# A change to a kernel

A Trainium2 kernel in raw Bass. Each change is traced through the code before it is run; then its result is given, and at the end why.

## The inputs

From the reference program:

~~~python
kernel_name = 'mk_recurrent_d1_jaxref_r8_95ae8a'
_drawn_inputs = setup_inputs
def setup_inputs(seed: int=0):
    np.random.seed(seed)
    _w = jnp.asarray
    def _L0_attn_setup():
        import jax, jax.numpy as jnp
        import numpy as np
        D_MODEL, N_HEADS, LATENT, ROPE = (512, 128, 64, 64)
        HEAD_DIM = D_MODEL // N_HEADS
        B, S = (2, 128)
        key = jax.random.key(seed)
        ks = jax.random.split(key, 9)
        def w(k, i, o):
            return jax.random.normal(k, (i, o), dtype=jnp.float32) * (1.0 / np.sqrt(i))
        return {'x': jax.random.normal(ks[0], (B, S, D_MODEL), dtype=jnp.float32), 'Wq_down': w(ks[1], D_MODEL, LATENT), 'Wq_up': w(ks[2], LATENT, N_HEADS * HEAD_DIM), 'Wq_rope': w(ks[3], D_MODEL, N_HEADS * ROPE), 'Wkv_down': w(ks[4], D_MODEL, LATENT), 'Wk_up': w(ks[5], LATENT, N_HEADS * HEAD_DIM), 'Wv_up': w(ks[6], LATENT, N_HEADS * HEAD_DIM), 'Wk_rope': w(ks[7], D_MODEL, ROPE), 'Wo': w(ks[8], N_HEADS * HEAD_DIM, D_MODEL)}
    _L0_attn_in = _L0_attn_setup()
    def _L0_ffn_setup():
        import jax, jax.numpy as jnp
        import numpy as np
        LORA_SCALING = 1.0 / 2.0
        def _qlora_linear(x, wq, A, B):
            w = jnp.tile(wq, (1, 4))
            base = x @ w.T
            lora = x @ A.T @ B.T
            return base + lora * LORA_SCALING
        key = jax.random.key(seed)
        ks = jax.random.split(key, 10)
        d, h, r = (512, 1376, 2)
        return {'x': jax.random.normal(ks[0], (16, 1, d), dtype=jnp.float32), 'w1q': jax.random.normal(ks[1], (h, d // 4), dtype=jnp.float32) * 0.02, 'a1': jax.random.normal(ks[2], (r, d), dtype=jnp.float32) * 0.02, 'b1': jax.random.normal(ks[3], (h, r), dtype=jnp.float32) * 0.02, 'w3q': jax.random.normal(ks[4], (h, d // 4), dtype=jnp.float32) * 0.02, 'a3': jax.random.normal(ks[5], (r, d), dtype=jnp.float32) * 0.02, 'b3': jax.random.normal(ks[6], (h, r), dtype=jnp.float32) * 0.02, 'w2q': jax.random.normal(ks[7], (d, h // 4), dtype=jnp.float32) * 0.02, 'a2': jax.random.normal(ks[8], (r, h), dtype=jnp.float32) * 0.02, 'b2': jax.random.normal(ks[9], (d, r), dtype=jnp.float32) * 0.02}
    _L0_ffn_in = _L0_ffn_setup()
    _d = {'L0_attn_x': _L0_attn_in['x'], 'L0_attn_Wq_down': _L0_attn_in['Wq_down'], 'L0_attn_Wq_up': _L0_attn_in['Wq_up'], 'L0_attn_Wq_rope': _L0_attn_in['Wq_rope'], 'L0_attn_Wkv_down': _L0_attn_in['Wkv_down'], 'L0_attn_Wk_up': _L0_attn_in['Wk_up'], 'L0_attn_Wv_up': _L0_attn_in['Wv_up'], 'L0_attn_Wk_rope': _L0_attn_in['Wk_rope'], 'L0_attn_Wo': _L0_attn_in['Wo'], 'L0_ffn_w1q': _L0_ffn_in['w1q'], 'L0_ffn_a1': _L0_ffn_in['a1'], 'L0_ffn_b1': _L0_ffn_in['b1'], 'L0_ffn_w3q': _L0_ffn_in['w3q'], 'L0_ffn_a3': _L0_ffn_in['a3'], 'L0_ffn_b3': _L0_ffn_in['b3'], 'L0_ffn_w2q': _L0_ffn_in['w2q'], 'L0_ffn_a2': _L0_ffn_in['a2'], 'L0_ffn_b2': _L0_ffn_in['b2']}
    _x0 = _d['L0_attn_x']
    _d['L0_attn_x'] = jax.random.normal(jax.random.fold_in(jax.random.key(seed), 1), (8, 256, 512), dtype=_x0.dtype)
    del _x0
    return _d
def setup_inputs(seed=0):
    import zlib
    import numpy as np
    out = dict(_drawn_inputs(seed))
    spreads = {}
    factors = {}
    for name, (base, spread) in spreads.items():
        noise = np.random.default_rng([zlib.crc32(name.encode()), seed]).standard_normal(out[name].shape)
        drawn = base * np.exp(spread * noise) if base else spread * noise
        out[name] = jnp.asarray(drawn.astype(out[name].dtype))
    for name, factor in factors.items():
        out[name] = (out[name] * factor).astype(out[name].dtype)
    return out
~~~

## The kernel

This version passes the check below. Parts that the changes do not touch are left out, as marked.

~~~python
import concourse.bass as bass
from concourse import mybir
from contextlib import ExitStack
F32 = mybir.dt.float32
F32R = mybir.dt.float32r
ALU = mybir.AluOpType
ACT = mybir.ActivationFunctionType
AX = mybir.AxisListType
B, S, D = 8, 256, 512
T = B * S
H, HD, LAT, ROPE = 128, 4, 64, 64
KD = D // 128
GH, SH = 16, 4
G, NS = H // GH, GH // SH
PH = 2
G2 = H // (PH * NS)
NBP = B // 2
NT = G2 * NBP
# ... lines 19 to 24 left out
NC = T // CH
NE = 13
NST = 6
# ... lines 28 to 30 left out
def region(nc, offset, *tensors):
    ctx = ExitStack()
    with ctx:
        if offset:
            ctx.enter_context(nc.sbuf_tensor(f"below_{tensors[0][0]}", [128, offset // 4], F32))
        return [ctx.enter_context(nc.sbuf_tensor(name, shape, dt)) for name, shape, dt in tensors]
# ... lines 37 to 45 left out
class AttentionSemaphores:
    def __init__(self, sem, ct_lo, w_ready):
        self.ct_lo, self.w_ready = ct_lo, w_ready
        self.proj_done = sem("proj_done")
        self.ct_in = [sem(f"ct_in{s}") for s in range(NS)]
        self.st_done = sem("st_done")
        self.av_done = sem("av_done")
        self.o_evac = sem("o_evac")
        self.o_stored = sem("o_stored")
        self.k_ready = sem("k_ready")
        self.ql_done = sem("ql_done")
def hold(eng, passed, semaphore, value):
    eng.wait_ge(semaphore, value)
    eng.sem_inc(passed, 1)
def wait(eng, semaphore, value):
    if not (isinstance(value, int) and value <= 0):
        eng.wait_ge(semaphore, value)
def load_w(sp, w_stage, wq_rope, g, s, w_staged):
    sp.dma_start(w_stage[:, s % 2, :, :],
                 wq_rope[bass.ds(g // 2, 1), s].rearrange("o p (k a n) -> (o p) k a n", k=KD, a=2)
                 [:, :, bass.ds(g % 2, 1), :].rearrange("p k a n -> p k (a n)")).then_inc(w_staged[s % 2], 16)
def tiles_stored(eng, stored, tiles):
    for i in range(NST):
        uses = [u // NST + 1 for u in tiles if u % NST == i]
        if uses:
            eng.wait_ge(stored[i], 16 * max(uses))
def load_c(sp, c_dram, c_in, g, bp, c_loaded):
    for a in range(2):
        sp.dma_start(c_in[64 + 32 * a:96 + 32 * a, :],
                     c_dram[a, bass.ds(32 * g, 32), bp * CH:(bp + 1) * CH]).then_inc(c_loaded, 16)
def load_attention(sp, o_dram, dst, n, c, loaded):
    for kt in range(KD):
        sp.dma_start(dst[:, kt, :],
                     o_dram[4 * kt:4 * kt + 4, :, bass.ds(c * CH, CH)]
                     .rearrange("g (e r) n -> (g e) r n", e=PH)[:, 16 * n:16 * n + 16, :]).then_inc(loaded, 16)
def attn_ffn_layer(nc, x, wq_down, wq_up, wq_rope, wkv_down, wk_up, wv_up, wk_rope, wo,
                   w1qT, a1T, b1T, w3qT, a3T, b3T, w2qT, a2T, b2T, out):
    v_dram = nc.dram_tensor("v_scratch", [T, H * HD], F32, kind="Internal").ap()
    c_dram = nc.dram_tensor("c_scratch", [2, H * HD, T], F32, kind="Internal").ap()
    s_dram = nc.dram_tensor("s_scratch", [128, T], F32, kind="Internal").ap()
    o_dram = nc.dram_tensor("o_scratch", [G2, 64, T], F32, kind="Internal").ap()
# ... lines 87 to 90 left out
    with top:
        def sb(ctx, name, shape, dt=F32):
            return ctx.enter_context(nc.sbuf_tensor(name, shape, dt))
        def sem(name):
            return top.enter_context(nc.semaphore(name))
        passed = sem("passed")
        stored = [sem(f"tile_stored{i}") for i in range(NST)]
        c_loaded = sem("c_loaded")
        ct_hi = sem("ct_hi")
        ct_lo = sem("ct_lo")
        ct_copy = sem("ct_copy")
        w_staged = [sem(f"w_staged{s}") for s in range(2)]
        w_hi = sem("w_hi")
        w_ready = sem("w_ready")
        pre = PreambleSemaphores(sem)
        at_sems = AttentionSemaphores(sem, ct_lo, w_ready)
# ... lines 107 to 110 left out
        with room:
# ... lines 112 to 119 left out
            ident = sb(room, "ident", [128, 128])
# ... lines 121 to 123 left out
            first = project_inputs(nc, sb, sem, passed, x_tok, wq_down, wkv_down, wk_rope, a1T, a3T, wv_up, wq_up, wk_up, v_dram, c_dram, s_dram,
                           xh, xl, kc, krlh, c_in, ident, w_stage, wh, wl, wq_rope, w_staged, w_hi, w_ready, probs, stage,
                           stored, c_loaded, ct_hi, ct_lo, ct_copy, lora_raw, pre, mk, xn_even, xs_sum)
            parts = attention(nc, sb, sem, at_sems, passed, xh, xl, kc, krlh, c_in, probs, w_stage, wh, wl, wq_rope,
                              w_staged, w_hi, w_ready, ident, v_dram, c_dram, o_dram, stored, c_loaded, ct_hi, ct_lo,
                              ct_copy, pre, *first[5:])
        ends = finish(nc, sb, at_sems, passed, sem, x_tok, xh, xl, parts[5], lora_raw, mk, ident, stored, s_dram, o_dram, r_dram, wo, w1qT, b1T, w3qT,
# ... lines 131 to 133 left out
        def _(sp):
            head, tail, rest = ends[0]
            first[0](sp, parts[6])
# ... lines 137 to 139 left out
        def _(pool):
            head, tail, rest = ends[1]
            first[1](pool)
# ... lines 143 to 145 left out
        def _(act):
            head, tail, rest = ends[2]
            first[2](act)
# ... lines 149 to 151 left out
        def _(dve):
            head, tail, rest = ends[3]
            first[3](dve)
# ... lines 155 to 157 left out
        def _(pe):
            head, tail, rest = ends[4]
            first[4](pe)
            parts[4](pe, head, tail)
            rest(pe)
def project_inputs(nc, sb, sem, passed, x_tok, wq_down, wkv_down, wk_rope, a1T, a3T, wv_up, wq_up, wk_up, v_dram, c_dram, s_dram,
                   xh, xl, kc, krlh, c_in, ident, w_stage, wh, wl, wq_rope, w_staged, w_hi, w_ready, probs, stage,
                   stored, c_loaded, ct_hi, ct_lo, ct_copy, lora_raw, pre, mk, xn_even, xs_sum):
# ... lines 166 to 168 left out
    ctx = ExitStack()
    with ctx:
# ... lines 171 to 186 left out
        ev = [ctx.enter_context(nc.psum_tensor(f"ev{i}", [128, 512], F32)) for i in range(4)]
        tp = [ctx.enter_context(nc.psum_tensor(f"tp{i}", [128, 512], F32)) for i in range(2)]
# ... lines 189 to 215 left out
        def by_vector(u):
            return u % NE in (1, 3, 5, 7) if u // NE == NC - 1 else u % NE in (3, 8)
        def bank(u):
            return u % NE % 4
        def wait_tile(eng, u):
            done = sum(by_vector(v) == by_vector(u) for v in range(u + 1))
            eng.wait_ge(dve_tiles if by_vector(u) else act_tiles, done)
# ... lines 223 to 226 left out
        def store_tile(sp, c, n):
            i, u = n % NTL, c * NE + n
            wait_tile(sp, u)
            tile = stage[:, u % NST, :]
            if n < 2 * NTL:
                sp.dma_start(c_dram[n // NTL, 128 * i:128 * i + 128, c * CH:(c + 1) * CH],
                             tile).then_inc(stored[u % NST], 16)
            elif n == NE - 1:
                sp.dma_start(s_dram[:, c * CH:(c + 1) * CH], tile).then_inc(stored[u % NST], 16)
            else:
                sp.dma_start(v_dram[c * CH + 128 * i:c * CH + 128 * i + 128, :], tile).then_inc(stored[u % NST], 16)
        def empty_tile(act, u):
            act.wait_ge(ev_done, u + 1)
            if u >= NST:
                act.wait_ge(stored[u % NST], 16 * (u // NST))
            nc.scalar.activation(stage[:, u % NST, :], ev[u % NE % 4][:, :], ACT.Copy).then_inc(act_tiles, 1)
        def sync(sp, first_content):
# ... lines 244 to 260 left out
            for c in range(NC):
                sp.wait_ge(pre.krh_done, c + 1)
                sp.dma_start(krlh[64:128, c * CH:(c + 1) * CH].bitcast(F32),
                             krh[:, c * CH:(c + 1) * CH].bitcast(F32)).then_inc(pre.krh_copied, 16)
                for n in range(NE if c + 1 < NC else LATE[1][0]):
                    store_tile(sp, c, n)
                    if c == NC - 1 and n == 3:
                        first_content(sp)
                if c < 2:
                    sp.wait_ge(w_ready, c + 1)
                    load_w(sp, w_stage, wq_rope, 0, c + 2, w_staged)
                if c == 0:
                    tiles_stored(sp, stored, range(2 * NTL))
                    load_c(sp, c_dram, c_in, 0, 0, c_loaded)
        def gpsimd(pool):
            def blocks_summed(c):
                pool.wait_ge(pre.xn_ready, (c + 1) * NTL)
                wait(pool, ev_done, (c - 1) * NE)
# ... lines 279 to 284 left out
            nc.gpsimd.memset(ident[:, :], 0.0).then_inc(zeroed, 1)
            pool.wait_ge(zeroed, 1)
            nc.gpsimd.affine_select(out=ident[:, :], in_=ident[:, :], compare_op=ALU.not_equal, fill=1.0,
                                    base=0, pattern=[[-1, 128]], channel_multiplier=1).then_inc(pre.ident_ready, 1)
            pool.wait_ge(pre.ident_ready, 1)
# ... lines 290 to 297 left out
            pool.wait_ge(pre.xn_ready, NTL)
# ... lines 299 to 307 left out
            for s in range(NS):
# ... lines 309 to 311 left out
                nc.gpsimd.tensor_tensor(wl[:, s], w_stage[:, s % 2], wh[:, s], ALU.subtract).then_inc(w_ready, 1)
                if s in (1, 2):
                    blocks_summed(s)
            pool.wait_ge(w_ready, NS)
            pool.wait_ge(ct_hi, 1)
            c = kc[64:128, :].rearrange("p (i n) -> p i n", i=4)
            for i in (1, 3):
                nc.gpsimd.tensor_copy(c[:, i, :], c[:, 0, :]).then_inc(ct_copy, 1)
            pool.wait_ge(ct_copy, 2)
# ... lines 321 to 323 left out
        def scalar(act):
            def hi_transposed(c, i):
                act.wait_ge(transposed, c * NTL + i + 1)
                nc.scalar.activation(xh[:, :, c * CH + i * 128:c * CH + i * 128 + 128],
                                     tp[i % 2][:, :].rearrange("p (k n) -> p k n", k=KD),
                                     ACT.Copy).then_inc(xh_done, 1)
# ... lines 330 to 333 left out
            def chunk(c):
                xs = slice(c * CH, (c + 1) * CH)
                act.wait_ge(c_done, c + 1)
                wait(act, ev_done, c * NE)
                nc.scalar.activation(cs[0:64, 0, :], cp[0:64, :], ACT.Copy).then_inc(c_hi, 1)
                nc.scalar.activation(cs[64:128, 1, :], cp[64:128, :], ACT.Copy).then_inc(c_hi, 1)
                act.wait_ge(pre.kr_done, c + 1)
                nc.scalar.activation(krh[:, xs], kp[0:64, :], ACT.Copy).then_inc(pre.krh_done, 1)
                nc.scalar.activation(lora_raw[:, xs], kp[64:128, :], ACT.Copy).then_inc(pre.lora_raw_done, 1)
                for n in range(NE if c + 1 < NC else LATE[1][0]):
                    u = c * NE + n
                    if n % 2 == 1 and n < 2 * NTL and c + 1 < NC:
                        hi_transposed(c + 1, n // 2)
                    if not by_vector(u):
                        empty_tile(act, u)
            root(0)
            act.wait_ge(small_loaded, 48)
            nc.scalar.activation(wsh[:, :, 0:128], ws[:, :, 0:128], ACT.Copy).then_inc(ws_hi, 1)
            for i in range(NTL):
                hi_transposed(0, i)
                if i == 1:
                    act.wait_ge(a_copied, 6)
                    nc.scalar.activation(wsh[:, :, 128:256], ws[:, :, 128:256], ACT.Copy).then_inc(ws_hi, 1)
            act.wait_ge(up_loaded, 96)
            for a in range(2):
                for j in range(2):
                    nc.scalar.activation(by_group(uph, a, j), by_launch(up_raw, a, j), ACT.Copy).then_inc(up_hi, 1)
            nc.scalar.activation(vh[:, :], up_raw[:, 2, :], ACT.Copy).then_inc(up_hi, 1)
            root(1)
            for c in range(NC):
# ... lines 364 to 366 left out
                if c == 1:
                    act.wait_ge(c_loaded, 32)
                    nc.scalar.activation(kc[64:128, 0:CH], c_in[64:128, :], ACT.Copy).then_inc(ct_hi, 1)
        def vector(dve):
# ... lines 371 to 375 left out
            def statistics(c):
                lo, hi = c * NTL, (c + 1) * NTL
                ts = slice(lo, hi)
                for i in range(lo, hi):
# ... lines 380 to 383 left out
                    last = nc.vector.bn_stats(stats[:, i, :], x_in[:, i, :])
                link(last)
                for i in range(lo, hi):
                    last = nc.vector.bn_aggr(mv[:, i, :], stats[:, i, :])
                link(last)
# ... lines 389 to 395 left out
            def normalise(c):
                for i in range(NTL):
# ... lines 398 to 401 left out
                    nc.vector.tensor_scalar(xn[c % 2][:, i, :], x_in[:, n, :], mv[:, n, 0:1], rs[:, 3, n:n + 1],
                                            ALU.subtract, ALU.mult).then_inc(pre.xn_ready, 1)
# ... lines 404 to 408 left out
            def chunk(c):
# ... lines 410 to 416 left out
                dve.wait_ge(pre.krh_done, c + 1)
                nc.vector.tensor_tensor(krlh[0:64, xs], kp[0:64, :], krh[:, xs], ALU.subtract).then_inc(pre.krl_done, 1)
                for n in range(NE if c + 1 < NC else LATE[1][0]):
                    u = c * NE + n
                    if n % 2 == 1 and n < 2 * NTL and c + 1 < NC:
                        lo_transposed(c + 1, n // 2)
                    if by_vector(u):
                        dve.wait_ge(ev_done, u + 1)
                        if u >= NST:
                            dve.wait_ge(stored[u % NST], 16 * (u // NST))
# ... lines 427 to 429 left out
            dve.wait_ge(pre.ident_ready, 1)
            for n, (lo, hi, scale) in enumerate(((8, 12, 1.0), (4, 8, 0.5), (4, 6, 1.0), (2, 4, 0.5))):
                nc.vector.tensor_reduce(mk[:, 2 * n:2 * n + 1],
                                        ident[:, :].rearrange("p (j c) -> p j c", j=4)[:, :, lo:hi],
# ... lines 434 to 446 left out
            for c in range(NC):
                chunk(c)
                if c == 1:
                    dve.wait_ge(ct_hi, 1)
                    nc.vector.tensor_tensor(kc[64:128, 2 * CH:3 * CH], c_in[64:128, :], kc[64:128, 0:CH],
                                            ALU.subtract).then_inc(ct_lo, 1)
        def raise_up(pe, c, n):
            a, i = n // NTL, slice((n % NTL) * 128, (n % NTL) * 128 + 128)
            u = c * NE + n
# ... lines 456 to 461 left out
            elif n == NE - 1:
                pe.wait_ge(xs_step, 3 * (c + 1))
                for i in range(NTL):
                    last = nc.tensor.transpose(ev[n % 4][:, 128 * i:128 * i + 128], xs_sum[:, c % 2, i, :], ident[:, :])
                last.then_inc(ev_done, 1)
# ... lines 467 to 470 left out
        def tensor(pe):
            def transpose(c, i):
                pe.wait_ge(pre.xn_ready, c * NTL + i + 1)
                wait(pe, xl_done, c * NTL + i - 1)
                for k in range(KD):
                    last = nc.tensor.transpose(tp[i % 2][:, k * 128:(k + 1) * 128],
                                               xn[c % 2][:, i, k * 128:(k + 1) * 128], ident[:, :])
                last.then_inc(transposed, 1)
            def project(c, dst, lo, done):
# ... lines 480 to 485 left out
                for k in range(KD):
                    last = nc.tensor.matmul(dst[:, :], wsl[:, k, lo:lo + 128], xh[:, k, xs],
                                            start=False, stop=(k == KD - 1))
                last.then_inc(done, 1)
            pe.wait_ge(pre.ident_ready, 1)
            for i in range(NTL):
                transpose(0, i)
            for c in range(NC):
# ... lines 494 to 497 left out
                wait(pe, pre.krl_done, c)
                wait(pe, pre.lora_raw_done, c)
                pe.wait_ge(ws_hi, 2)
                project(c, kp, 128, pre.kr_done)
                pe.wait_ge(c_lo, 2 * c + 2)
                if c == 0:
                    pe.wait_ge(up_lo, 5)
                for n in range(NE if c + 1 < NC else LATE[1][0]):
# ... lines 506 to 514 stand in the diff
    with ctx:
        slot1 = sb(ctx, "slot1", [128, NS, PH, 2, S], F32R)
        slot2 = sb(ctx, "slot2", [128, NS, PH, 2, S], F32R)
        k1 = sb(ctx, "k1", [128, NS, 2, S], F32R)
# ... lines 519 to 526 stand in the diff
        krh = kc[0:64, :]
        st = ctx.enter_context(nc.psum_tensor("st", [128, 2, 2, PH * S], F32))
        sx = ctx.enter_context(nc.psum_tensor("sx", [128, 2, 512], F32))
        pj = ctx.enter_context(nc.psum_tensor("pj", [128, 2 * S], F32))
        ob = ctx.enter_context(nc.psum_tensor("ob", [128, 2, S], F32))
        slot_zeroed = sem("slot_zeroed")
        k1_filled = sem("k1_filled")
        vx_filled = sem("vx_filled")
        proj_done = at_sems.proj_done
        qh_done = sem("qh_done")
        ql_done = at_sems.ql_done
        s2_done = sem("s2_done")
        k_ready = at_sems.k_ready
# ... lines 540 to 546 stand in the diff
        exp_done = sem("exp_done")
        v_loaded = sem("v_loaded")
        vx_ready = sem("vx_ready")
        av_done = at_sems.av_done
        o_evac = at_sems.o_evac
        o_stored = at_sems.o_stored
        class At:
            def __init__(self, g, first, last):
                self.g, self.first, self.last = g, first, last
            def live(self, k):
                return (k >= 0 or not self.first) and (k < STEPS or not self.last)
            def step(self, k):
                return self.g * STEPS + k
            def turn(self, k):
                return self.g * NBP + k // NS
        def groups(eng, body, head, tail):
            at = At(0, True, False)
            for k in range(STEPS):
                body(at, k)
                head(eng, k)
            with eng.Fori(1, G2 - 1) as g:
                at = At(g, False, False)
                for k in range(STEPS):
                    body(at, k)
            at = At(G2 - 1, False, True)
            for k in range(STEPS + 7):
                body(at, k)
                tail(eng, k)
        def load_content(sp, at, k):
            s, u = k % NS, at.step(k)
            c = content[(k // NS) % 2]
            if not at.live(k - NS):
                sp.wait_ge(slot_zeroed, s + 1)
                sp.wait_ge(k1_filled, s + 1)
            if k > 1 or not at.first:
                hold(sp, passed, k_ready, u + 1)
            if s == 0:
                hold(sp, passed, ct_hi, at.turn(k) + 1)
                hold(sp, passed, ct_lo, at.turn(k) + 1)
                hold(sp, passed, ct_copy, 2 * at.turn(k) + 2)
            sp.dma_start(k1[64:KC, s, :, :].bitcast(F32),
                         c[32 + 8 * s:40 + 8 * s, 0:3, :].bitcast(F32)).then_inc(ct_in[s], 16)
            for e in range(PH):
                r = 64 + 12 * e
                sp.dma_start(slot1[r:r + 12, s, e, :, :].bitcast(F32),
                             c[8 * s + 4 * e:8 * s + 4 * e + 4, 1:4, :].bitcast(F32)).then_inc(ct_in[s], 16)
        def first_content(sp):
            for k in range(2):
                load_content(sp, At(0, True, False), k)
# ... lines 596 to 604 stand in the diff
                    hold(sp, passed, vx_ready, at.step(k) - NS)
                if at.first:
                    tiles_stored(sp, stored, range(NE * bp + 8, NE * bp + 12))
                sp.dma_start(v_it[:, bp % 2, :, :],
                             v_dram[bp * CH:(bp + 1) * CH, bass.ds(at.g * (PH * NS * HD), PH * NS * HD)]
                             .rearrange("(n p) d -> p n d", p=128)).then_inc(v_loaded, 16)
            def next_content(at, k):
                bp = (k // NS + 1) % NBP
                if at.first and bp:
                    tiles_stored(sp, stored, range(NE * bp, NE * bp + 8))
                load_c(sp, c_dram, c_in, at.g if bp else at.g + 1, bp, c_loaded)
            def store_o(at, k):
                bp = (k // NS) % NBP
                g = at.g if k >= 0 else at.g - 1
                hold(sp, passed, o_evac, at.turn(k) + 1)
                for h in range(2):
                    b = 2 * bp + h
                    sp.dma_start(o_dram[bass.ds(g, 1), :, b * S:(b + 1) * S].rearrange("a p n -> (a p) n"),
                                 o_sb[64 * h:64 * h + 64, :]).then_inc(o_stored, 16)
            def stage_w(g, s, ready):
                hold(sp, passed, w_ready, ready)
                load_w(sp, w_stage, wq_rope, g, s, w_staged)
            def body(at, k):
                if k % 2 and at.live(k - 3) and not (at.last and k > STEPS):
                    max_rows(at, k - 3)
                if at.live(k) and k < STEPS:
                    if k > 1 or not at.first:
                        load_content(sp, at, k)
                    if k % NS == 0:
                        load_v(at, k)
                        if at.live(k + NS):
                            next_content(at, k)
                if at.first:
                    for n in LATE.get(k, ()):
                        store_tile(sp, NC - 1, n)
                if at.last and k > STEPS:
                    if k in (STEPS + 1, STEPS + 6):
                        store_o(at, k - 6 if k == STEPS + 1 else k - 7)
                elif k % NS == 2 and at.live(k - 7):
                    store_o(at, k - 7)
                if not at.last:
# ... lines 646 to 650 left out
        def gpsimd(pool, head, tail):
            def pads(s):
                nc.gpsimd.memset(k1[64:96, s].bitcast(F32), -1.0).then_inc(k1_filled, 1)
                nc.gpsimd.memset(slot1[64:96, s].bitcast(F32), 0.0).then_inc(slot_zeroed, 1)
            def body(at, k):
                s, u = k % NS, at.step(k)
                if at.live(k) and k < STEPS:
                    bp = k // NS
                    if at.live(k - NS):
                        hold(pool, passed, st_done, 2 * u - 6)
                    nc.gpsimd.tensor_copy(k1[0:64, s, :, :].rearrange("p a n -> p (a n)"),
                                          krh[:, bp * CH:(bp + 1) * CH]).then_inc(k_ready, 1)
                    if at.first and k < 2:
# ... lines 664 to 667 left out
                    if s == 2 and at.live(k + 2):
                        hold(pool, passed, k_ready, u + 1)
                        copies(k // NS + 1, at.turn(k) + 1)
                        hold(pool, passed, ct_copy, 2 * at.turn(k) + 4)
                if at.live(k - 4) and k - 4 < STEPS:
                    kk = k - 4
                    if at.live(kk - NS):
                        hold(pool, passed, av_done, u - 7)
                    elif kk == 0:
                        pool.wait_ge(vx_filled, NS + 1)
                    if s == 0:
                        hold(pool, passed, v_loaded, 16 * (at.turn(kk) + 1))
# ... lines 680 to 683 left out
                if k in (13, 14, 15) and not at.last:
                    refill(at.g + 1, k - 13)
                if k == 0 and not at.first:
                    refill(at.g, 3)
            def copies(parity, t):
                c = content[parity % 2]
                hold(pool, passed, ct_hi, t + 1)
                for i in (1, 3):
                    nc.gpsimd.tensor_copy(c[:, i, :], c[:, 0, :]).then_inc(ct_copy, 1)
# ... lines 693 to 698 stand in the diff
                nc.gpsimd.memset(vx[:, s, :, :, 16 + 4 * s:20 + 4 * s], 1.0).then_inc(vx_filled, 1)
            pool.wait_ge(vx_filled, NS + 1)
            pool.wait_ge(pre.kr_done, NC)
            pool.wait_ge(pre.xn_ready, T // 128)
            for s in range(2):
                pads(s)
            pool.wait_ge(slot_zeroed, 2)
            pool.wait_ge(k1_filled, 2)
            pool.wait_ge(pre.krh_done, NC)
            groups(pool, body, head, tail)
        def scalar(act, head, tail):
            def content_hi(parity, t):
                act.wait_ge(c_loaded, 32 * (t + 1))
                nc.scalar.activation(content[parity % 2][:, 0, :], c_in[64:128, :], ACT.Copy).then_inc(ct_hi, 1)
            def body(at, k):
                s = k % NS
                if at.live(k - 1) and k <= STEPS:
                    act.wait_ge(proj_done, at.step(k))
                    if at.first and k <= NS:
                        act.wait_ge(slot_zeroed, k)
                    for e in range(PH):
                        nc.scalar.activation(slot1[0:64, (k - 1) % NS, e, :, :],
                                             pj[64 * e:64 * e + 64, :].rearrange("p (a n) -> p a n", a=2),
                                             ACT.Copy).then_inc(qh_done, 1)
                if at.first and k == 1:
                    nc.scalar.activation(warm[:, :], ident[:, 0:8], ACT.Exp)
                if at.first:
                    for n in LATE.get(k, ()):
                        empty_tile(act, (NC - 1) * NE + n)
                if s == 1 and at.live(k - 6):
                    act.wait_ge(av_done, at.step(k) - 5)
# ... lines 730 to 743 stand in the diff
                    exponentials(at, k - 4, 1)
                if k % 2 == 0 and at.live(k - 3) and k - 3 < STEPS:
                    exponentials(at, k - 3, 0)
                if s == 2 and k < STEPS and at.live(k + 2):
                    content_hi(k // NS + 1, at.turn(k) + 1)
                if k in (13, 14, 15) and not at.last:
                    refill(at.g + 1, k - 13)
                if k == 0 and not at.first:
                    refill(at.g, 3)
            def exponentials(at, k, kt):
                v = at.step(k)
                if kt == 0 and at.live(k - NS):
# ... lines 756 to 758 left out
            def refill(g, s):
                act.wait_ge(w_staged[s % 2], 32 * g + 16 * (s // 2) + 16)
                nc.scalar.activation(wh[:, s], w_stage[:, s % 2], ACT.Copy).then_inc(w_hi, 1)
            groups(act, body, head, tail)
        def vector(dve, head, tail):
            def content_lo(parity, t):
                c = content[parity % 2]
                dve.wait_ge(ct_hi, t + 1)
# ... lines 767 to 779 stand in the diff
                        dve.wait_ge(qh_done, 2 * at.step(k) + e - 1)
# ... lines 781 to 786 stand in the diff
                if k % NS == 2 and k < STEPS and at.live(k + 2):
                    content_lo(k // NS + 1, at.turn(k) + 1)
            groups(dve, body, head, tail)
        def tensor(pe, head, tail):
            def values(at, k, steps=1):
                s, v = k % NS, at.step(k)
                if steps:
                    pe.wait_ge(exp_done, 2 * (v + steps))
                    pe.wait_ge(vx_ready, v + steps)
                if at.first and k == 0:
                    pe.wait_ge(vx_filled, NS + 1)
                if s == 0:
                    if at.live(k - NS):
                        pe.wait_ge(o_evac, at.turn(k))
                for kt in range(2):
                    for h in range(2):
                        for e in range(PH):
                            j = 32 * (PH * h + e)
                            last = nc.tensor.matmul(ob[j:j + 32, 0, :], vx[:, s, 2 * h + kt, e, :],
                                                    probs[:, s, kt, h, e * S:(e + 1) * S],
# ... lines 807 to 815 stand in the diff
                if kt == 0 and k % 2 == 0:
# ... lines 817 to 822 stand in the diff
                for h in range(2):
                    ks = (b + h) * S + kt * 128
                    for n, (kk, q, n_rows) in enumerate(((k1[0:KC + 1, s, h, kt * 128:kt * 128 + 128], slot1, KC + 1),
                                                         (krlh[:, ks:ks + 128], slot2, 128))):
                        last = nc.tensor.matmul(st[:, kt, h, :].rearrange("p (e n) -> p e n", e=PH), kk,
                                                q[0:n_rows, s, :, h, :], start=(n == 0), stop=(n == 1))
                last.then_inc(st_done, 1)
            def row_scores(at, k, half):
                s, v = k % NS, at.step(k)
                if at.live(k - 1) or half:
                    pe.wait_ge(red_done, 2 * v + half)
                if not half:
                    pe.wait_ge(qh_done, 2 * v + 2)
# ... lines 836 to 843 stand in the diff
                                                slot1[0:KC, s, half, h, qt * 128:qt * 128 + 128], k1[0:KC, s, h, :],
                                                start=True, stop=True)
                last.then_inc(smax_done, 1)
            def project(at, k):
                s, v = k % NS, at.step(k)
                ts = slice((k // NS) * CH, (k // NS + 1) * CH)
                if k < NS:
                    pe.wait_ge(w_ready, NS * at.g + s + 1)
                if at.live(k - 1):
                    pe.wait_ge(ql_done, 2 * v)
                for c in range(KD):
                    for n, (w, xx) in enumerate(((wh, xh), (wh, xl), (wl, xh))):
                        last = nc.tensor.matmul(pj[:, :], w[:, s, c, :], xx[:, c, ts],
                                                start=(c == 0 and n == 0), stop=(c == KD - 1 and n == 2))
                last.then_inc(proj_done, 1)
            def body(at, k):
                if at.first:
                    for n in LATE.get(k, ()):
                        raise_up(pe, NC - 1, n)
                ending = at.last and k in (STEPS + 1, STEPS + 2, STEPS + 3)
                if k % 2 and not ending:
# ... lines 865 to 872 stand in the diff
                    if k % 2 == 0:
                        scores(at, k - 4, 0)
                    scores(at, k - 4, 1)
                if at.live(k - 1) and k <= STEPS:
                    row_scores(at, k - 1, 0)
                if k % 2 == 0 and at.live(k - 3) and k - 3 < STEPS:
                    scores(at, k - 3, 0)
                if k < STEPS:
                    project(at, k)
                if at.last and k == STEPS:
                    for v in (k - 6, k - 5):
# ... lines 884 to 891 stand in the diff
           w2qT, a2T, b2T, out_tok):
    NR = len(FR)
    NI = CH // 128
    MT = 11
    LR = 4 * RANK + 4
    PIECE = (32, 32, FR[2] - 64)
    x_raw, = region(nc, 32768, ("x_raw", [128, KD, T], F32))
    a2, = region(nc, 3 * T * 4 + 3 * CH * 4, ("a2", [128, NR, 4, 32], F32))
# ... lines 900 to 920 left out
    with banks:
        up1, ap0, ap1, yp0, gp1, up0, gp0, zp = [
            banks.enter_context(nc.psum_tensor(name, [128, CH], F32))
# ... lines 924 to 982 left out
    def ending(c):
# ... lines 984 to 986 left out
    def load_den(sp, c):
        sp.dma_start(den1[int(c == 1)][:, :], o_dram[:, :, c * CH:(c + 1) * CH].rearrange("g (e n s r) t -> (g e) n s r t", e=PH, n=2, r=HD)
# ... lines 989 to 995 left out
    def load_num(sp, c):
        for kt in range(KD):
            sp.dma_start(num[:, kt, :],
                         o_dram[4 * kt:4 * kt + 4, :, c * CH:(c + 1) * CH]
                         .rearrange("g (e r) n -> (g e) r n", e=PH)[:, 0:16, :]).then_inc(num_loaded, 16)
    def sync_head(sp, k):
        if k == 5:
            tiles_stored(sp, stored, range(NC * NE))
# ... lines 1004 to 1007 left out
    def sync_tail(sp, k):
# ... lines 1009 to 1029 left out
        if k == 12:
            sp.wait_ge(at_sems.ct_lo, NT)
            sp.wait_ge(at_sems.o_stored, 32 * (NT - 3))
            load_den(sp, 0)
        if k == 13:
            sp.wait_ge(at_sems.proj_done, projected(11))
            sp.dma_start(wo_raw, wo.rearrange("(k p) n -> p k n", p=128)).then_inc(wo_loaded, 16)
        if k == 16:
            sp.wait_ge(at_sems.proj_done, projected(15))
            load_num(sp, 0)
            for landed in at_sems.ct_in:
                sp.wait_ge(landed, 48 * NT)
            sp.dma_start(lora[64:128, :].bitcast(F32), lora[0:64, :].bitcast(F32)).then_inc(lora_copied, 16)
            sp.wait_ge(at_sems.k_ready, NS * NT)
            sp.wait_ge(at_sems.o_stored, 32 * (NT - 2))
# ... lines 1045 to 1063 left out
    def sync_rest(sp):
# ... lines 1065 to 1087 left out
        sp.wait_ge(at_sems.av_done, NS * NT)
        sp.wait_ge(at_sems.o_stored, 32 * NT)
# ... lines 1090 to 1093 left out
    def pool_tail(pool, k):
        if k == 1:
            pool.wait_ge(at_sems.w_ready, NS * G2)
            nc.gpsimd.memset(b13_raw[:, :], 0.0).then_inc(b_zero, 1)
        if k in (4, 8):
            w = k // 4 - 1
            pool.wait_ge(at_sems.proj_done, projected(4 * w + 3))
# ... lines 1101 to 1105 left out
        if k == 16:
            pool.wait_ge(at_sems.proj_done, projected(15))
            nc.gpsimd.memset(a2[:, :, :, :], 0.0).then_inc(ab2_zero, 1)
            nc.gpsimd.memset(b2_raw, 0.0).then_inc(ab2_zero, 1)
    def pool_rest(pool):
# ... lines 1111 to 1115 left out
        def chunk(c):
            for i in range(NI):
                if c + 1 < NC:
                    normalise(c + 1, i)
                if ending(c) and i == NI - 1:
# ... lines 1121 to 1132 left out
    def act_head(act, k):
        if k in (3, 6, 9, 12):
            c = k // 3 - 1
            wait(act, lora_done, c)
            nc.scalar.activation(lora_hi[:, :], lora_raw[:, c * CH:(c + 1) * CH], ACT.Copy).then_inc(lora_hi_done, 1)
        if k in (7, 10, 13, 15):
            c = (7, 10, 13, 15).index(k)
            act.wait_ge(s_loaded[c], 16)
            nc.scalar.activation(sh[:, c * CH:(c + 1) * CH], s_raw[:, c * CH:(c + 1) * CH], ACT.Copy).then_inc(sh_done, 1)
    def act_tail(act, k):
        if k in (9, 13, 15):
# ... lines 1144 to 1146 left out
            nc.scalar.activation(b13_hi[:, :], b13_raw[:, 256 * i:256 * i + 256], ACT.Copy, scale=0.5).then_inc(b_hi_done, 1)
        if k in (8, 12):
            w = k // 4 - 2
            act.wait_ge(w13_loaded[w], 48)
            for j in (0, 2):
                nc.scalar.activation(weight(xh, w)[:, j:j + 2, :], weight(x_raw, w)[:, j:j + 2, :],
                                     ACT.Copy).then_inc(w13_hi, 1)
        if k in (15, 16):
            j = 2 * (k - 15)
            act.wait_ge(wo_loaded, 16)
            nc.scalar.activation(woh[:, j:j + 2, :], wo_raw[:, j:j + 2, :], ACT.Copy).then_inc(wo_hi, 1)
        if k == 20:
            nc.scalar.activation(spare[:, :], mk[:, :], ACT.Silu)
    def act_rest(act):
        def hi_part(c, r):
# ... lines 1162 to 1165 left out
            nc.scalar.activation(hh[0:n, r, :], hsum[0:n, 1, :], ACT.Copy).then_inc(hh_done, 1)
        def weights_hi(m):
            if m == 3:
                act.wait_ge(w2_loaded, 32)
                nc.scalar.activation(w2h[:, 0:2, :], w2_raw[:, 0:2, :], ACT.Copy).then_inc(w2_hi, 1)
                nc.scalar.activation(w2h[0:FR[2], 2, :], w2_raw[0:FR[2], 2, :], ACT.Copy).then_inc(w2_hi, 1)
            if m == 6:
                act.wait_ge(b2_loaded, 16 * 12)
                nc.scalar.activation(zh[:, :], b2_raw, ACT.Copy, scale=0.5).then_inc(b2_hi, 1)
        def chunk(c):
            for m in range(MT):
# ... lines 1177 to 1188 left out
                if 0 <= kt < KD:
# ... lines 1190 to 1192 left out
                    nc.scalar.activation(oh[:, kt, :], num[:, kt, :], ACT.Copy).then_inc(oh_done, 1)
# ... lines 1194 to 1199 left out
            nc.scalar.activation(zh[:, :], zp[:, :], ACT.Copy).then_inc(zh_done, 1)
# ... lines 1201 to 1251 left out
    def vector_rest(dve):
# ... lines 1253 to 1259 left out
        def add_block(c, r, j):
            n = FR[r]
            step = (c * NR + r) * 3 + j
            dve.wait_ge(hid_done, c * MT + min(4 * r + j, MT - 1) + 1)
            if j > 1:
                dve.wait_ge(hs_step, step - 1)
# ... lines 1266 to 1276 left out
        def chunk(c):
# ... lines 1278 to 1312 left out
            for i in range(NI):
# ... lines 1314 to 1321 left out
                if ending(c) and i == NI - 1:
# ... lines 1323 to 1328 left out
    def wide(pe, c, m):
        cs = slice(c * CH, (c + 1) * CH)
        r, j = m // 4, m % 4
        for w, (dst, done) in enumerate(((gp, gate_done), (up, up_done))):
            wide_h, wide_l = (x[:, j, w * CH + 128 * r:w * CH + 128 * r + 128] for x in (xh, xl))
            nc.tensor.matmul(dst[m % 2][:, :], wide_h, sh[:, cs], start=(m % 2 == 0), stop=False)
            nc.tensor.matmul(dst[m % 2][:, :], wide_h, sl[:, cs], start=False, stop=False)
            last = nc.tensor.matmul(dst[m % 2][:, :], wide_l, sh[:, cs], start=False, stop=(m % 2 == 1))
            if m % 2:
                last.then_inc(done, 1)
    def tensor_tail(pe, k):
        if k == 17:
            pe.wait_ge(w13_lo, 4)
            pe.wait_ge(sl_done, NC)
            pe.wait_ge(at_sems.ql_done, 2 * NS * NT)
            wide(pe, 0, 0)
    def tensor_rest(pe):
        def chunk(c):
            cs = slice(c * CH, (c + 1) * CH)
            banks = (gp, gate_done), (up, up_done)
            def narrow(m):
                r, j = m // 4, m % 4
                for w, (dst, done) in enumerate(banks):
                    row = 32 * (2 * w + j % 2)
                    lo = 384 * (j // 2) + 128 * r
                    last = nc.tensor.matmul(dst[m % 2][:, :], b13[row:row + LR, lo:lo + 128], lora[row:row + LR, cs],
                                            start=(m % 2 == 1), stop=(m % 2 == 0), tile_position=(row, 0))
                    if m % 2 == 0:
                        last.then_inc(done, 1)
# ... lines 1358 to 1362 left out
            def low_rank(r):
                n = FR[r]
                pe.wait_ge(hid_done, c * MT + min(4 * r + 4, MT))
                if r == 0:
                    wait(pe, g_done, c * NI)
                    if starting(c):
                        pe.wait_ge(a2_done, 2)
                        pe.wait_ge(at_sems.o_evac, NT)
                for j in range(4):
                    last = nc.tensor.matmul(zp[32 * j:32 * j + 32, :], a2[0:n, r, j, :], hid[0:n, r % 2, j, :],
                                            start=(r == 0), stop=(r == NR - 1), tile_position=(0, 32 * j))
                last.then_inc(zmm_done, 1)
            def attn_out(i):
# ... lines 1376 to 1381 left out
                for k in range(KD):
                    for n, (o, w) in enumerate(((oh, woh), (oh, wol), (ol, woh))):
                        last = nc.tensor.matmul(ap[i % 2][:, :], o[:, k, i * 128:(i + 1) * 128], w[:, k, :],
                                                start=(k == 0 and n == 0), stop=(k == KD - 1 and n == 2))
                last.then_inc(a_done, 1)
# ... lines 1387 to 1407 left out
            for i in range(NI):
# ... lines 1409 to 1419 left out
                if 1 <= i < NI - 1 and not (ending(c) and i == NI - 2):
                    attn_out(i + 1)
                if ending(c) and i == NI - 1:
# ... lines 1423 to 1462 left out
~~~

## The check

Each version is built for the chip and then run in the instruction-level simulator with its race detector on. The run must end, and the outputs must be finite and agree with the reference within bounds. A version can fail by a data race, a semaphore race, a deadlock, NaN or inf, wrong values, a read of memory that it has not written, or a refusal by the build. The simulator fills memory that was never written with NaN and refuses most reads of bytes that still belong to an earlier tile.

## Change 1, to the kernel above

~~~diff
--- before.py
+++ after.py
@@ -506,9 +506,9 @@
                     if n % 2 == 1 and n < 2 * NTL and c + 1 < NC:
                         transpose(c + 1, n // 2)
                     raise_up(pe, c, n)
-        return sync, gpsimd, scalar, vector, tensor, store_tile, empty_tile, raise_up
+        return sync, gpsimd, scalar, vector, tensor, store_tile, empty_tile, raise_up, wait_tile
 def attention(nc, sb, sem, at_sems, passed, xh, xl, kc, krlh, c_in, probs, w_stage, wh, wl, wq_rope, w_staged, w_hi,
-              w_ready, ident, v_dram, c_dram, o_dram, stored, c_loaded, ct_hi, ct_lo, ct_copy, pre, store_tile, empty_tile, raise_up):
+              w_ready, ident, v_dram, c_dram, o_dram, stored, c_loaded, ct_hi, ct_lo, ct_copy, pre, store_tile, empty_tile, raise_up, wait_tile):
     KC = 64 + 3 * HD * PH
     STEPS = NBP * NS
     ctx = ExitStack()
@@ -519,8 +519,8 @@
         kx = sb(ctx, "kx", [128, T], F32R)
         v_it = sb(ctx, "v_it", [128, 2, 4, PH * NS * HD])
         vx = sb(ctx, "vx", [128, NS, 4, PH, 32])
-        mx = sb(ctx, "mx", [128, 2, 16])
-        mrow = sb(ctx, "mrow", [16, 2, 128], F32R)
+        mx = sb(ctx, "mx", [128, 2, 32], F32R)
+        mrow = sb(ctx, "mrow", [32, 2, 128])
         o_sb = sb(ctx, "o_sb", [128, S])
         warm = sb(ctx, "warm", [128, 8])
         content = [c[64:128, :].rearrange("p (i n) -> p i n", i=4) for c in (kc, kx)]
@@ -540,7 +540,7 @@
         ct_in = at_sems.ct_in
         smax_done = sem("smax_done")
         red_done = sem("red_done")
-        mt_done = sem("mt_done")
+        mx_zeroed = sem("mx_zeroed")
         mrow_ready = sem("mrow_ready")
         mrow_in = [sem(f"mrow_in{i}") for i in range(2)]
         st_done = at_sems.st_done
@@ -596,9 +596,9 @@
         def sync(sp, head, tail):
             def max_rows(at, k):
                 p = (k // 2) % 2
-                hold(sp, passed, mrow_ready, at.g * (STEPS // 2) + k // 2 + 1)
+                hold(sp, passed, mrow_ready, 4 * (at.g * (STEPS // 2) + k // 2 + 1))
                 sp.dma_start(slot1[KC:KC + 1, 2 * p:2 * p + 2, :, :, :].bitcast(F32),
-                             mrow[:, p, :].bitcast(F32)).then_inc(mrow_in[p], 16)
+                             mrow[0:16, p, :]).then_inc(mrow_in[p], 16)
             def load_v(at, k):
                 bp = (k // NS) % NBP
                 if at.live(k - 2 * NS):
@@ -693,6 +693,7 @@
             def refill(g, s):
                 hold(pool, passed, w_hi, g * NS + s + 1)
                 nc.gpsimd.tensor_tensor(wl[:, s], w_stage[:, s % 2], wh[:, s], ALU.subtract).then_inc(w_ready, 1)
+            nc.gpsimd.memset(mx[:, :, :].bitcast(F32), 0.0).then_inc(mx_zeroed, 1)
             nc.gpsimd.memset(vx[:, :, :, :, :], 0.0).then_inc(vx_filled, 1)
             pool.wait_ge(vx_filled, 1)
             for s in range(NS):
@@ -730,14 +731,11 @@
                     if at.live(k - 6 - NS):
                         act.wait_ge(o_stored, 32 * at.turn(k - 6))
                     nc.scalar.activation(o_sb[:, :], ob[:, 0, :], ACT.Copy).then_inc(o_evac, 1)
-                if k % 2 and at.live(k - 3) and k - 3 < STEPS:
+                if at.last and k in (STEPS + 1, STEPS + 3):
                     p = (k - 3) // 2
-                    act.wait_ge(mt_done, at.g * (STEPS // 2) + p + 1)
-                    nc.scalar.activation(mrow[:, p % 2, :], sx[0:16, 0, 0:128], ACT.Copy).then_inc(mrow_ready, 1)
-                    if at.last and k > STEPS:
-                        act.wait_ge(mrow_ready, at.g * (STEPS // 2) + p + 1)
-                        act.dma_start(slot1[KC:KC + 1, 2 * (p % 2):2 * (p % 2) + 2, :, :, :].bitcast(F32),
-                                      mrow[:, p % 2, :].bitcast(F32)).then_inc(mrow_in[p % 2], 16)
+                    act.wait_ge(mrow_ready, 4 * (at.g * (STEPS // 2) + p + 1))
+                    act.dma_start(slot1[KC:KC + 1, 2 * (p % 2):2 * (p % 2) + 2, :, :, :].bitcast(F32),
+                                  mrow[0:16, p % 2, :]).then_inc(mrow_in[p % 2], 16)
                 if at.live(k - 4) and k - 4 < STEPS:
                     if k % 2 == 0:
                         exponentials(at, k - 4, 0)
@@ -767,13 +765,22 @@
                 nc.vector.tensor_tensor(c[:, 2, :], c_in[64:128, :], c[:, 0, :], ALU.subtract).then_inc(ct_lo, 1)
             def maxima(at, k, half):
                 p, i = (k // 2) % 2, k % 2
+                if at.first and k == 0:
+                    dve.wait_ge(mx_zeroed, 1)
                 dve.wait_ge(smax_done, 2 * at.step(k) + half + 1)
                 lo = 8 * i + 4 * half
                 nc.vector.tensor_reduce(mx[:, p, lo:lo + 4], sx[:, :, :].rearrange("p a (b k) -> p (a b) k", b=2),
                                         axis=AX.X, op=ALU.max).then_inc(red_done, 1)
+            def max_row(at, k):
+                dve.wait_ge(red_done, 2 * at.step(k) + 4)
+                for j in range(4):
+                    nc.vector.transpose(mrow[:, (k // 2) % 2, 32 * j:32 * j + 32],
+                                        mx[32 * j:32 * j + 32, (k // 2) % 2, :].bitcast(F32)).then_inc(mrow_ready, 1)
             def body(at, k):
                 if at.live(k - 2) and k - 2 < STEPS:
                     maxima(at, k - 2, 1)
+                if k == STEPS + 1:
+                    max_row(at, k - 3)
                 if at.live(k - 1) and k <= STEPS:
                     s = (k - 1) % NS
                     for e in range(PH):
@@ -781,6 +788,8 @@
                         nc.vector.tensor_tensor(slot2[64:128, s, e, :, :],
                                                 pj[64 * e:64 * e + 64, :].rearrange("p (a n) -> p a n", a=2),
                                                 slot1[0:64, s, e, :, :], ALU.subtract).then_inc(ql_done, 1)
+                if k % 2 and at.live(k - 3) and k < STEPS:
+                    max_row(at, k - 3)
                 if at.live(k - 1) and k <= STEPS:
                     nc.vector.tensor_copy(slot2[0:64, s], slot1[0:64, s]).then_inc(s2_done, 1)
                     maxima(at, k - 1, 0)
@@ -807,9 +816,6 @@
                                                     start=(s == 0 and kt == 0), stop=(s == NS - 1 and kt == 1),
                                                     tile_position=(0, j))
                 last.then_inc(av_done, 1)
-            def transpose_maxima(at, k):
-                pe.wait_ge(red_done, 2 * at.step(k) + 4)
-                nc.tensor.transpose(sx[0:16, 0, 0:128], mx[:, (k // 2) % 2, :], ident[:, :]).then_inc(mt_done, 1)
             def scores(at, k, kt):
                 s, v = k % NS, at.step(k)
                 b = 2 * ((k // NS) % NBP)
@@ -817,6 +823,7 @@
                     if at.first and k == 0:
                         pe.wait_ge(pre.krl_done, NC)
                         pe.wait_ge(pre.krh_copied, 16 * NC)
+                        wait_tile(pe, NC * NE - 1)
                     pe.wait_ge(mrow_in[s // 2], 16 * (at.turn(k) + 1))
                 if at.live(k - 1):
                     pe.wait_ge(exp_done, 2 * v - 1 + kt)
@@ -836,8 +843,6 @@
                     pe.wait_ge(ct_in[s], 48 * (at.turn(k) + 1))
                     if at.first and k < 2:
                         pe.wait_ge(k_ready, k + 1)
-                    if k % 2 == 0 and at.live(k - 2):
-                        pe.wait_ge(mrow_ready, at.g * (STEPS // 2) + k // 2)
                 for h in range(2):
                     for qt in range(2):
                         last = nc.tensor.matmul(sx[:, h, qt * S:(qt + 1) * S],
@@ -865,8 +870,6 @@
                     if at.live(k - 7):
                         values(at, k - 7, 2)
                         values(at, k - 6, 0)
-                    if at.live(k - 3) and k - 3 < STEPS:
-                        transpose_maxima(at, k - 3)
                 if ending and k > STEPS + 1:
                     values(at, k - 6)
                 if at.live(k - 4) and k - 4 < STEPS:
@@ -884,8 +887,6 @@
                         values(at, v)
                 if at.live(k - 1) and k <= STEPS:
                     row_scores(at, k - 1, 1)
-                if ending and k == STEPS + 1:
-                    transpose_maxima(at, k - 3)
             groups(pe, body, head, tail)
         return sync, gpsimd, scalar, vector, tensor, kx, first_content
 def finish(nc, sb, at_sems, passed, sem, x_tok, xh, xl, lora, lora_raw, mk, ident, stored, s_dram, o_dram, r_dram, wo, w1qT, b1T, w3qT, b3T,
~~~

### Trace

1. The hunks, in order.
 - `project_inputs` also returns `wait_tile`, and `attention` takes it.
 - `mx` becomes [128, 2, 32] F32R, and `mrow` becomes [32, 2, 128] F32.
 - Semaphore `mt_done` goes and `mx_zeroed` arrives.
 - `max_rows` on SP waits for 4 times the old `mrow_ready` value and sends `mrow[0:16, p, :]`.
 - Pool zeroes `mx` and increments `mx_zeroed`.
 - ACT no longer copies `sx[0:16, 0, 0:128]` to `mrow`. Its DMA now runs under `if at.last and k in (STEPS + 1, STEPS + 3)`.
 - DVE gets `max_row`, made of four transposes of 32×32, each incrementing `mrow_ready`. It is called at `k == STEPS + 1` and at odd `k < STEPS`.
 - PE loses `transpose_maxima`, its two calls and one `mrow_ready` wait. `scores` gains `wait_tile(pe, NC * NE - 1)`.

2. Constants. `NS` = SH = 4, because `GH, SH = 16, 4` and only `G, NS = H // GH, GH // SH` sets it: NS = 16 // 4 = 4. `PH` = 2, so `G2` = 128 // 8 = 16. `NBP` = 4, so STEPS = 16. There are STEPS // 2 = 8 pairs of steps in a group and 128 pairs over 16 groups. `KC` = 64 + 24 = 88.

3. Shapes. `maxima` writes columns `lo = 8 * i + 4 * half`, four wide, so columns 0 to 15 hold the pair. After the transpose these are rows 0 to 15 of `mrow`, with 128 query positions along the row. The DMA moves 16 × 128 = 2048 words into `slot1[88, 2p:2p+2]`, which is 2 × 2 × 2 × 256 = 2048. The four inputs start at partitions 0, 32, 64 and 96, and every output starts at 0. The Trainium skill's Vector page gives a DVE transpose as 32×32 blocks, SBUF to SBUF, which matches. Each transpose has a single tensor input, so the clause on two inputs in different quadrants does not apply.

4. Are columns 16 to 31 of `mx` written before a transpose reads them? Pool's memset covers all of `mx`, and `if at.first and k == 0: dve.wait_ge(mx_zeroed, 1)` stands before the first `maxima`. Every transpose follows that on DVE. Nothing else writes those columns, so the NaN fill is never met. The memset cannot wipe a maximum either, since the first reduce waits for it.

5. Does `max_row` see finished maxima? For pair K0, `red_done` must reach 2·step(K0) + 4, which counts both halves of K0 and K0+1. In body K0+3, `maxima(at, k - 2, 1)` issues the second half of K0+1 before the call. For K0 = 0 the value is 4: `maxima(0,0)`, `maxima(0,1)`, `maxima(1,0)` and `maxima(1,1)` are issued by body 3. The wait is met, and it covers the read after write on the same engine.

6. Can DVE overwrite `mrow[:, p]` while the DMA of four steps earlier still reads it? PE's `scores(K0-4, 0)` runs in body K0 and waits for `mrow_in[s // 2]`, that DMA's full count. PE then issues `row_scores(K0+1, 1)` in body K0+2, whose `smax_done` gates the last `maxima` and so the `red_done` needed by `max_row`. MATMULs complete in program order, so the overwrite is ordered.

7. Can the DMA overwrite row 88 of `slot1` while older scores read it? `scores(K0-3, 0)` runs in body K0 and `scores(K0-3, 1)` in body K0+1. Both come before `row_scores(K0+1, 1)` in body K0+2 on PE. The same chain through `smax_done`, `red_done` and `mrow_ready` orders them before the DMA. The initial zeroing of rows 64 to 95 is awaited by SP in `load_content` for the slots concerned.

8. The removed PE wait on `mrow_ready` protected `sx` from the next row scores while ACT copied the transposed maxima out. `sx` is now read only by `maxima`, and `pe.wait_ge(red_done, 2 * v + half)` covers that. The removed ACT copy also ordered ACT's last projection tiles before later PE work; `wait_tile(pe, NC * NE - 1)` takes that place. That tile has u % NE = 12, not in (1, 3, 5, 7), so the wait is on `act_tiles`. The value of `LATE` is left out, so where ACT empties that tile is not settled here.

9. Count the increments of `mrow_ready`. In the first group `max_row` runs at k = 3, 5, ..., 15, because `at.live(-2)` is false at k = 1: 7 pairs. A middle group adds k = 1 for the previous group's pair 14: 8 pairs. The last group has k = 1, 3, ..., 15 and the extra call at k = STEPS + 1 = 17: 9 pairs. The total is 7 + 14 × 8 + 9 = 128 pairs, or 512 increments. `mrow_ready` is a local name of `attention`, is not in `at_sems`, and its former ACT producer is gone.

10. SP's waits against this. For step k of pair k // 2 the target is 4·(8g + k // 2 + 1). The first, in body 3, is 4. In a middle group at k = 1, `max_rows(at, -2)` gives 4·(8g − 1 + 1) = 32g, exactly the previous groups' pairs. In the last group, body 15 handles step 12: 4·(120 + 6 + 1) = 508. All are reachable, and the branch `not (at.last and k > STEPS)` leaves pair 14 to ACT.

11. ACT's waits in the last group, g = 15. At k = 17, `p = (k - 3) // 2` = 7 and the wait is 4·(120 + 7 + 1) = 512. That is the final total, reached once DVE has run its call at k = 17.

12. At k = STEPS + 3 = 19, is the branch reached? The last loop is `for k in range(STEPS + 7)`, so k goes to 22, and 19 is in the tuple. Then `p` = 16 // 2 = 8 and `act.wait_ge(mrow_ready, 4 * (at.g * (STEPS // 2) + p + 1))` asks for 4·(120 + 8 + 1) = 516. Only 512 increments are made. The old guard was `k - 3 < STEPS`, which is 16 < 16, false at k = 19, so the old code had no such wait.

13. Could DVE issue another four? At k = 19 on DVE, `k == STEPS + 1` is false and `k < STEPS` is false. No step 16 exists: `row_scores` stops at k = 16 and `maxima` at k = 17. No producer remains, so ACT stays at this wait on every schedule. The exponentials at k = 19 follow the wait in the same body, and so do later `o_evac` increments. With `at.live(k - 4) and k - 4 < STEPS`, step 15 still has ACT work there, so PE's `values` waits on `exp_done` and SP's `store_o` on `o_evac` also stall.

14. Weighing. The transposes, the zeroing, the buffer reuse and the reachable counts close. The wait for 516 on a semaphore that ends at 512 is certain and independent of timing. It stops the ACT queue near the end of attention. The forecast is a hang.

Verdict before the run: it deadlocks (chance of passing: 3 in 100).

### Result

The version failed with a data race.

~~~text
PsumBankConflict: PSUM bank conflict (core 0): DVE READ(sx) and the earlier PE WRITE(up0) both use PSUM bank 5, partitions 0-31, and nothing orders them: the earlier instruction is PE instruction #9446 and engine DVE is only synchronized with PE instructions through #9436.
Prior Instruction I-7258 :  PE Matmult out=[dt.float32@up0_set:[[512, 128], [1, 512]]] in=[dt.float32r@sh_set:[[2048, 128], [1, 512]], dt.float32r@xl_set+512:[[8192, 128], [1, 128]]] start_tensor_calc=False stop_tensor_calc=False tile_size=(128, 128) tile_position=(0, 0) 
Current Instruction I-4111 : DVE TensorReduce wait:S[smax_done]>=512 out=[dt.float32r@mx_set+44:[[64, 128], [1, 4]]] in=[dt.float32@sx_set:[[1024, 128], [256, 4], [1, 256]]] op=AluOpType.max axis=AxisListType.X  update:S[red_done]++1
~~~

## Trying a fix

`TensorReduce` on DVE waits for `smax_done` >= 512: it is `maxima` of step 255, half 1, reading `sx`. The other party is PE's matmul into `up0`, which reads `sh` and `xl`: `wide(pe, 0, 0)`, called by `tensor_tail` at k = 17. That call waits for `ql_done`, but DVE issues the last `ql_done` increments in body 16 and this reduce in body 17, so nothing holds PE back. Before change 1, `transpose_maxima(at, k - 3)` at `STEPS + 1` waited for `red_done` 2·254 + 4 = 512 before the tail. Removing it dropped that edge. The wait must return on PE before tail 17; the old place serves. Step 12's impossible `mrow_ready` 516 is also present: ACT's DMA branch must run only at `STEPS + 1`.

~~~diff
--- before.py
+++ after.py
@@ -732,5 +732,5 @@
                         act.wait_ge(o_stored, 32 * at.turn(k - 6))
                     nc.scalar.activation(o_sb[:, :], ob[:, 0, :], ACT.Copy).then_inc(o_evac, 1)
-                if at.last and k in (STEPS + 1, STEPS + 3):
+                if at.last and k == STEPS + 1:
                     p = (k - 3) // 2
                     act.wait_ge(mrow_ready, 4 * (at.g * (STEPS // 2) + p + 1))
@@ -888,4 +888,6 @@
                 if at.live(k - 1) and k <= STEPS:
                     row_scores(at, k - 1, 1)
+                if ending and k == STEPS + 1:
+                    pe.wait_ge(red_done, 2 * at.step(k - 2) + 2)
             groups(pe, body, head, tail)
         return sync, gpsimd, scalar, vector, tensor, kx, first_content
~~~

At k = 17 PE waits for `red_done` 2·255 + 2 = 512, the final total, so every read of `sx` ends before `wide` writes. DVE reaches that reduce needing only `smax_done` 512 from PE's body 16, so no cycle arises. ACT then asks only for 512 on `mrow_ready`, which is reached. The risk left is in `finish`, mostly unseen: an ordering or buffer placement there may have leaned on the removed transposes. A pass is likely. Chance of passing: 82 in 100.

The patched version passed the check.

The run confirms that the patched version passes the check; it was not run on a chip. The patch cures the race: PE now waits for DVE's last reduce before `wide(pe, 0, 0)` writes. The wait could also stand in `tensor_tail` before `wide`, with `red_done` passed through `at_sems`. No run tested the two hunks apart, so the hang at 516 rests on the code. The forecast's "needing only" also rests on DVE's left-out tail calls.

## Why change 1 failed

The deciding rule is the message's: a PE write and a DVE read in one PSUM bank and the same 32-partition quadrant must be ordered, under whatever tensor names. Before the change, the `red_done` wait inside `transpose_maxima` protected the last reduce's read of `sx`; PE's last remaining one, in `row_scores`, reaches only 2·255 + 1 = 511. The Trainium skill's PSUM page says that such an overlap raises `PSUM_COLLISION` and spoils reads, so a chip could give wrong maxima. For the second fault, a wait above a semaphore's final total never ends.

The trace in hindsight. Step 8 went wrong: "`sx` is now read only by `maxima`, and `pe.wait_ge(red_done, 2 * v + half)` covers that." It assumed that the next writer of those banks is always another `row_scores`. The step listed the removed `mrow_ready` wait but not the `red_done` wait removed with `transpose_maxima`, nor what PE ran after it at `k == STEPS + 1`. Counting banks from the printed declarations and reading `tensor_tail` would have shown it.

Steps 11 to 13 recount correctly by the code, though no run reported that hang: the race was met first, and the patched version has both mended. Step 14 was wrong that the buffer reuse closes. Its forecast of a hang missed the race, which lies in body 17, before body 19.

To carry over. When an instruction is removed together with its wait, find the later accesses that the wait also ordered, under other tensor names in the same memory too, and check that some remaining wait, on whatever semaphore, directly or through another engine, still orders each conflicting one. In PSUM, two engines conflict by bank and quadrant.
